# A change to a kernel

A Trainium2 kernel in raw Bass. Each change is traced through the code before it is run; then its result is given, and at the end why.

## The inputs

From the reference program:

~~~python
kernel_name = 'mk_rec_standalone_d1_rec_r8_f21417'
_drawn_inputs = setup_inputs
def setup_inputs(seed: int=0):
    np.random.seed(seed)
    _w = jnp.asarray
    def _rec_inputs():
        import jax
        import jax.numpy as jnp
        _rk = jax.random.key(seed)
        r_user_item_matrix = jax.random.uniform(jax.random.fold_in(_rk, 1), (2048, 750), jnp.float32, 0.0, 1)
        r_user_emb = -2.51807e-05 + 0.0199885 * jax.random.normal(jax.random.fold_in(_rk, 2), (2048, 64), jnp.float32)
        return (r_user_item_matrix, r_user_emb)
    r_user_item_matrix, r_user_emb = _rec_inputs()
    def _L0_rec_setup():
        import jax, jax.numpy as jnp
        import numpy as np
        U, I, F, H = (1000, 750, 128, 64)
        key = jax.random.key(seed)
        ks = jax.random.split(key, 7)
        return {'user_item_matrix': jax.random.uniform(ks[0], (U, I), dtype=jnp.float32), 'item_feature_matrix': jax.random.normal(ks[1], (I, F), dtype=jnp.float32), 'user_emb': jax.random.normal(ks[2], (U, H), dtype=jnp.float32) * 0.02, 'feat_w': jax.random.normal(ks[3], (F, H), dtype=jnp.float32) * (1.0 / np.sqrt(F)), 'feat_b': jax.random.normal(ks[4], (H,), dtype=jnp.float32) * 0.01, 'gcn_w': jax.random.normal(ks[5], (H, H), dtype=jnp.float32) * (1.0 / np.sqrt(H)), 'gcn_b': jax.random.normal(ks[6], (H,), dtype=jnp.float32) * 0.01}
    _L0_rec_all = _L0_rec_setup()
    _L0_rec_in = {k: v for k, v in _L0_rec_all.items() if k in ('item_feature_matrix', 'feat_w', 'feat_b', 'gcn_w', 'gcn_b')}
    del _L0_rec_all
    return {'r_user_item_matrix': r_user_item_matrix, 'r_user_emb': r_user_emb, 'L0_rec_item_feature_matrix': _L0_rec_in['item_feature_matrix'], 'L0_rec_feat_w': _L0_rec_in['feat_w'], 'L0_rec_feat_b': _L0_rec_in['feat_b'], 'L0_rec_gcn_w': _L0_rec_in['gcn_w'], 'L0_rec_gcn_b': _L0_rec_in['gcn_b']}
def setup_inputs(seed=0):
    import zlib
    import numpy as np
    out = dict(_drawn_inputs(seed))
    spreads = {}
    factors = {}
    for name, (base, spread) in spreads.items():
        noise = np.random.default_rng([zlib.crc32(name.encode()), seed]).standard_normal(out[name].shape)
        drawn = base * np.exp(spread * noise) if base else spread * noise
        out[name] = jnp.asarray(drawn.astype(out[name].dtype))
    for name, factor in factors.items():
        out[name] = (out[name] * factor).astype(out[name].dtype)
    return out
~~~

## The kernel

This version passes the check below.

~~~python
from contextlib import ExitStack
import concourse.bass as bass
from concourse import mybir
def lightgcn_scores(
    nc: bass.Bass,
    ratings: bass.AP,
    ratings_T: bass.AP,
    weights_emb_T: bass.AP,
    item_feat_T: bass.AP,
    small: bass.AP,
    scores: bass.AP,
):
    f32 = mybir.dt.float32
    ALU, ACT, AX = mybir.AluOpType, mybir.ActivationFunctionType, mybir.AxisListType
    P = 128
    USERS, ITEMS = ratings.shape
    H = 64
    TILES = USERS // P
    PAIRS = TILES // 2
    CH = 6
    IC = ITEMS // CH
    HALF = ITEMS // 2
    ONE = 32
    WIDE = ITEMS // 3
    EARLY, LATE = 4, TILES - 2
    LOADS = [(0, 1), (1, 1), (2, 1), (3, 1), (4, 2), (6, 2), (8, 2)] + [(t, 1) for t in range(10, TILES)]
    GROUPS = [(0,), (1,), (2, 3), (4, 5), (6,), (7,)]
    FLOOR = 1e-8
    R_dram = ratings.rearrange("(p t) i -> p t i", p=P)
    Y_dram = scores.rearrange("(p t) i -> p t i", p=P)
    Y_rows = scores.rearrange("(p t) i -> p (t i)", p=P)
    group_of = [next(g for g, pairs in enumerate(GROUPS) if j in pairs) for j in range(PAIRS)]
    def column_of(j):
        g = group_of[j]
        before = sum(len(GROUPS[k]) for k in range(g % 2, g, 2))
        return (before + GROUPS[g].index(j)) * P
    def load_of(t):
        return next(n for n, (first, k) in enumerate(LOADS) if first <= t < first + k)
    with ExitStack() as ctx:
        def sb(name, shape, dt=f32):
            return ctx.enter_context(nc.sbuf_tensor(name, shape, dt))
        def sem(name):
            return ctx.enter_context(nc.semaphore(name))
        R = sb("R", [P, TILES, ITEMS])
        RT = sb("RT", [P, PAIRS, CH, 2, P])
        Y = sb("Y", [P, TILES * ITEMS])
        S = sb("S", [P, small.shape[1]])
        ident, fwT, gb_row = S[:, 0:P], S[0:H, P:2 * P], S[:, 2 * P:2 * P + H]
        gb, fb = S[:, 2 * P + H:2 * P + H + 1], S[:, 2 * P + H + 1:2 * P + H + 2]
        WET = sb("WET", [P, P + PAIRS * P])
        WD, ET = WET[:, 0:P], WET[:, P:].rearrange("p (j n) -> p j n", j=PAIRS)
        FT = sb("FT", [P, ITEMS])
        zeros = sb("zeros", [P, 1], mybir.dt.bfloat16)
        ones = sb("ones", [P, ONE])
        FW = sb("FW", [P, H + 1])
        EW = sb("EW", [P, PAIRS, 2, H])
        XT = sb("XT", [P, HALF])
        half_neg = sb("half_neg", [P, TILES])
        rsum = sb("rsum", [P, TILES])
        rdeg = sb("rdeg", [P, TILES])
        du = sb("du", [P, TILES])
        sdeg = sb("sdeg", [P, TILES])
        duEW = sb("duEW", [P, TILES, H])
        bS = sb("bS", [P, TILES, H])
        Q = sb("Q", [P, TILES, H])
        csum = sb("csum", [3 * ONE, WIDE])
        cdeg = sb("cdeg", [IC, CH])
        di = sb("di", [IC, CH])
        Z = sb("Z", [IC, CH, H])
        V1 = sb("V1", [P, HALF])
        V2 = sb("V2", [P, HALF])
        V3 = sb("V3", [P, HALF])
        Vo = sb("Vo", [P, HALF])
        Vs = sb("Vs", [P, HALF])
        U = sb("U", [P, PAIRS, P])
        PB = [ctx.enter_context(nc.psum_tensor(f"PB{i}", [P, 512], f32)) for i in range(8)]
        B_U, B_G, B_X, B_CS, B_DI, B_CT, B_XT = (0, 1), 2, 3, 4, 5, 6, 7
        SLOTS = [(4, 5), (6, 7), (2, 3)]
        s_zeros, s_ones, s_half = sem("s_zeros"), sem("s_ones"), sem("s_half")
        s_small, s_feat = sem("s_small"), sem("s_feat")
        s_ET = [sem("s_ETa"), sem("s_ETb")]
        s_R = [sem(f"s_R{n}") for n in range(len(LOADS))]
        s_RT = [sem(f"s_RT{j}") for j in range(PAIRS)]
        s_fw_mm, s_fw, s_EW_mm, s_EW = (sem(f"s_{n}") for n in ("fw_mm", "fw", "EW_mm", "EW"))
        s_rsum, s_rdeg, s_du, s_duEW = (sem(f"s_{n}") for n in ("rsum", "rdeg", "du", "duEW"))
        s_sdeg, s_bS, s_Q, s_QP = (sem(f"s_{n}") for n in ("sdeg", "bS", "Q", "QP"))
        s_part, s_cs_mm, s_csum, s_ct, s_cdeg = (sem(f"s_{n}") for n in ("part", "cs_mm", "csum", "ct", "cdeg"))
        s_di, s_DI, s_Z = sem("s_di"), sem("s_DI"), sem("s_Z")
        s_X_mm, s_X, s_XT = sem("s_X_mm"), sem("s_X"), sem("s_XT")
        s_G, s_V1, s_V2, s_V3, s_Vo, s_Vs = (sem(f"s_{n}") for n in ("G", "V1", "V2", "V3", "Vo", "Vs"))
        s_U_mm, s_U = sem("s_U_mm"), sem("s_U")
        s_S = [sem("s_SA"), sem("s_SB")]
        s_Y = [sem("s_YA"), sem("s_YB")]
        s_stored = sem("s_stored")
        block = ctx.enter_context(nc.Block())
        def part(j):
            return Y[:, (8 + j) * ITEMS:(9 + j) * ITEMS]
        @block.sync
        def _(sp):
            half = P + PAIRS // 2 * P
            def load(n):
                t, k = LOADS[n]
                sp.dma_start(R[:, t:t + k, :], R_dram[:, t:t + k, :]).then_inc(s_R[n], 16)
            sp.dma_start(WET[:, 0:half], weights_emb_T[:, 0:half]).then_inc(s_ET[0], 16)
            load(0)
            load(1)
            sp.dma_start(WET[:, half:], weights_emb_T[:, half:]).then_inc(s_ET[1], 16)
            sp.dma_start(S[:, :], small).then_inc(s_small, 16)
            load(2)
            load(3)
            sp.dma_start(FT[:, :], item_feat_T).then_inc(s_feat, 16)
            for n in range(4, len(LOADS)):
                load(n)
            for j in range(PAIRS):
                sp.dma_start(RT[:, j, :, :, :], ratings_T[j]).then_inc(s_RT[j], 16)
            for j in range(PAIRS - 2):
                for s in range(2):
                    sp.wait_ge(s_Y[s], 2 * j + 2)
                sp.dma_start(Y_dram[:, 2 * j:2 * j + 2, :],
                             Y[:, 2 * j * ITEMS:(2 * j + 2) * ITEMS]).then_inc(s_stored, 16)
            for j in (PAIRS - 2, PAIRS - 1):
                first, middle = 2 * j * ITEMS, 2 * j * ITEMS + HALF
                for s in range(2):
                    sp.wait_ge(s_Y[s], 2 * j + 1)
                    at = first + 3 * HALF * s
                    sp.dma_start(Y_rows[:, at:at + HALF], Y[:, at:at + HALF]).then_inc(s_stored, 16)
                if j < PAIRS - 1:
                    for s in range(2):
                        sp.wait_ge(s_Y[s], 2 * j + 2)
                    sp.dma_start(Y_rows[:, middle:middle + ITEMS], Y[:, middle:middle + ITEMS]).then_inc(s_stored, 16)
            sp.wait_ge(s_Y[1], 2 * PAIRS)
            sp.dma_start(Y_rows[:, middle + HALF:middle + ITEMS],
                         Y[:, middle + HALF:middle + ITEMS]).then_inc(s_stored, 16)
            sp.wait_ge(s_stored, 16 * (PAIRS + 5))
        def scores_out(j, x, s):
            at = (2 * j + s) * ITEMS + (s ^ x) * HALF
            return Y[:, at:at + HALF]
        @block.scalar
        def _(act):
            for t in range(TILES):
                act.wait_ge(s_R[load_of(t)], 16)
                if t >= 8:
                    act.wait_ge(s_rsum, t - 7)
                nc.scalar.activation(Y[:, t % 8 * ITEMS:(t % 8 + 1) * ITEMS], R[:, t, :], ACT.Identity,
                                     accum_out=rsum[:, t:t + 1]).then_inc(s_rsum, 1)
            def propagated(g):
                first, k = GROUPS[g][0], len(GROUPS[g])
                at = column_of(first)
                act.wait_ge(s_U_mm, g + 1)
                nc.scalar.copy(U[:, first:first + k, :],
                               PB[B_U[g % 2]][:, at:at + k * P].rearrange("p (j u) -> p j u", u=P)).then_inc(s_U, 1)
            def evict(j, x):
                n = 2 * j + x
                act.wait_ge(s_S[0], n + 1)
                nc.scalar.activation(scores_out(j, x, 0), PB[SLOTS[n % 3][0]][:, 0:HALF], ACT.Copy,
                                     scale=du[:, 2 * j:2 * j + 1]).then_inc(s_Y[0], 1)
            act.wait_ge(s_du, PAIRS)
            act.wait_ge(s_rsum, TILES)
            propagated(0)
            act.wait_ge(s_V3, 1)
            nc.scalar.activation(Vo[:, :], V3[:, :], ACT.Identity, bias=gb).then_inc(s_Vo, 1)
            propagated(1)
            evict(0, 0)
            evict(0, 1)
            propagated(2)
            for j in (1, 2):
                evict(j, 0)
                evict(j, 1)
            propagated(3)
            for j in (3, 4):
                evict(j, 0)
                evict(j, 1)
            propagated(4)
            evict(5, 0)
            evict(5, 1)
            evict(6, 0)
            propagated(5)
            evict(6, 1)
            evict(7, 0)
            evict(7, 1)
            at = (TILES - 2) * ITEMS + HALF
            act.wait_ge(s_Y[0], 2 * PAIRS)
            nc.scalar.dma_start(Y_rows[:, at:at + HALF], Y[:, at:at + HALF]).then_inc(s_stored, 16)
        @block.gpsimd
        def _(pool):
            nc.gpsimd.memset(half_neg[:, :], -0.5).then_inc(s_half, 1)
            pool.wait_ge(s_half, 1)
            def inverse_roots(j):
                both = slice(2 * j, 2 * j + 2)
                pool.wait_ge(s_rsum, 2 * j + 2)
                nc.gpsimd.tensor_scalar(rdeg[:, both], rsum[:, both], 1.0, FLOOR, ALU.add, ALU.max).then_inc(s_rdeg, 1)
                pool.wait_ge(s_rdeg, j + 1)
                nc.gpsimd.tensor_tensor(du[:, both], rdeg[:, both], half_neg[:, 0:2], ALU.pow).then_inc(s_du, 1)
            def scaled(j):
                both = slice(2 * j, 2 * j + 2)
                pool.wait_ge(s_du, j + 1)
                pool.wait_ge(s_EW, j // 4 + 1)
                nc.gpsimd.tensor_tensor(duEW[:, both, :], EW[:, j, :, :], du[:, both].unsqueeze(2)
                                        .to_broadcast([P, 2, H]), ALU.mult).then_inc(s_duEW, 1)
            def degrees_scaled(n):
                tiles = slice(8 * n, 8 * n + 8)
                pool.wait_ge(s_du, 4 * n + 4)
                nc.gpsimd.tensor_tensor(sdeg[:, tiles], rdeg[:, tiles], du[:, tiles], ALU.mult).then_inc(s_sdeg, 1)
            def biased(tiles):
                nc.gpsimd.tensor_tensor(bS[:, tiles, :], gb_row.unsqueeze(1).to_broadcast([P, 8, H]),
                                        sdeg[:, tiles].unsqueeze(2).to_broadcast([P, 8, H]),
                                        ALU.mult).then_inc(s_bS, 1)
                pool.wait_ge(s_bS, 1)
                nc.gpsimd.tensor_tensor(Q[:, tiles, :], bS[:, tiles, :], duEW[:, tiles, :],
                                        ALU.add).then_inc(s_QP, 1)
            for j in range(4):
                inverse_roots(j)
                scaled(j)
            degrees_scaled(0)
            for j in range(4, PAIRS - 1):
                inverse_roots(j)
                scaled(j)
            inverse_roots(PAIRS - 1)
            pool.wait_ge(s_cdeg, 1)
            nc.gpsimd.tensor_tensor(di[:, :], cdeg[:, :], half_neg[0:IC, 0:CH], ALU.pow).then_inc(s_di, 1)
            scaled(PAIRS - 1)
            degrees_scaled(1)
            pool.wait_ge(s_small, 16)
            pool.wait_ge(s_sdeg, 2)
            pool.wait_ge(s_duEW, PAIRS)
            biased(slice(8, 16))
        @block.vector
        def _(dve):
            nc.vector.memset(zeros[:, :], 0.0).then_inc(s_zeros, 1)
            nc.vector.memset(ones[:, :], 1.0).then_inc(s_ones, 1)
            for k in range(2):
                dve.wait_ge(s_EW_mm, k + 1)
                nc.vector.tensor_copy(EW[:, 4 * k:4 * k + 4, :, :],
                                      PB[B_U[k]][:, :].rearrange("p (j s h) -> p j s h", s=2, h=H)).then_inc(s_EW, 1)
            dve.wait_ge(s_fw_mm, 1)
            nc.vector.tensor_copy(FW[:, :], PB[B_X][:, 0:H + 1]).then_inc(s_fw, 1)
            dve.wait_ge(s_X_mm, 1)
            dve.wait_ge(s_fw, 1)
            nc.vector.tensor_scalar(XT[:, :], PB[B_X][:, 0:HALF], FW[:, H:H + 1], None, ALU.add).then_inc(s_X, 1)
            for j in range(EARLY // 2, LATE // 2):
                for t in (2 * j, 2 * j + 1):
                    dve.wait_ge(s_R[load_of(t)], 16)
                nc.vector.reduce_sum(part(j - EARLY // 2), R[:, 2 * j:2 * j + 2, :].rearrange("p t i -> p i t"),
                                     AX.X).then_inc(s_part, 1)
            dve.wait_ge(s_small, 16)
            dve.wait_ge(s_sdeg, 1)
            dve.wait_ge(s_duEW, 4)
            for t in range(8):
                nc.vector.scalar_tensor_tensor(out=Q[:, t, :], in0=gb_row, scalar=sdeg[:, t:t + 1],
                                               in1=duEW[:, t, :], op0=ALU.mult, op1=ALU.add).then_inc(s_Q, 1)
            dve.wait_ge(s_cs_mm, 1)
            nc.vector.tensor_scalar(csum[:, :], PB[B_CS][0:3 * ONE, 0:WIDE], 1.0, FLOOR,
                                    ALU.add, ALU.max).then_inc(s_csum, 1)
            dve.wait_ge(s_ct, 1)
            nc.vector.tensor_copy(cdeg[:, :].rearrange("p (a k) -> p a k", k=2),
                                  PB[B_CT][0:IC, 0:2 * P].rearrange("p (k a r) -> p a k r", k=2, r=ONE)[:, 0:3, :, 0]
                                  ).then_inc(s_cdeg, 1)
            dve.wait_ge(s_di, 1)
            dve.wait_ge(s_XT, 1)
            nc.vector.tensor_tensor(Z[:, :, :].rearrange("p (b c) h -> p c b h", b=2),
                                    PB[B_XT][0:IC, 0:CH * H].rearrange("p (c b h) -> p c b h", b=2, h=H),
                                    di[:, :].rearrange("p (b c) -> p c b", b=2).unsqueeze(3)
                                    .to_broadcast([IC, CH // 2, 2, H]), ALU.mult).then_inc(s_Z, 1)
            dve.wait_ge(s_DI, 1)
            dve.wait_ge(s_X, 1)
            nc.vector.tensor_tensor(V1[:, :], PB[B_DI][:, 0:HALF], XT[:, :], ALU.mult).then_inc(s_V1, 1)
            dve.wait_ge(s_V1, 1)
            dve.wait_ge(s_G, 1)
            nc.vector.tensor_tensor(V2[:, :], PB[B_G][:, 0:HALF], V1[:, :], ALU.add).then_inc(s_V2, 1)
            dve.wait_ge(s_V2, 1)
            nc.vector.tensor_tensor(V3[:, :], PB[B_DI][:, 0:HALF], V2[:, :], ALU.mult).then_inc(s_V3, 1)
            dve.wait_ge(s_V3, 1)
            dve.wait_ge(s_small, 16)
            for s in range(2):
                own, other = slice(H * s, H * s + H), slice(H - H * s, 2 * H - H * s)
                nc.vector.tensor_scalar(Vs[other, :], V3[own, :], gb[own, :], None, ALU.add).then_inc(s_Vs, 1)
            dve.wait_ge(s_du, PAIRS)
            for j in range(PAIRS):
                for x in range(2):
                    n = 2 * j + x
                    dve.wait_ge(s_S[1], n + 1)
                    nc.vector.tensor_scalar(scores_out(j, x, 1), PB[SLOTS[n % 3][1]][:, 0:HALF],
                                            du[:, 2 * j + 1:2 * j + 2], None, ALU.mult).then_inc(s_Y[1], 1)
        @block.tensor
        def _(pe):
            def warm(columns):
                nc.tensor.matmul(PB[B_XT][:, 0:columns], zeros[:, :].to_broadcast([P, P]),
                                 zeros[:, :].to_broadcast([P, columns]), start=True, stop=True)
            def embed(k):
                pe.wait_ge(s_ET[0], 16)
                pe.wait_ge(s_ET[k], 16)
                for n in range(4):
                    last = nc.tensor.matmul(PB[B_U[k]][:, P * n:P * n + P], ET[:, 4 * k + n, :], WD,
                                            start=True, stop=True, skip_group_check=True)
                last.then_inc(s_EW_mm, 1)
            def feature_weights():
                pe.wait_ge(s_small, 16)
                nc.tensor.matmul(PB[B_X][:, 0:H], fwT, WD[0:H, 0:H], start=True, stop=True, skip_group_check=True)
                for b in range(2):
                    rows = slice(H * b, H * b + H)
                    last = nc.tensor.matmul(PB[B_X][rows, H:H + 1], WD[rows, rows], fb[rows, :],
                                            start=True, stop=True, skip_group_check=True)
                last.then_inc(s_fw_mm, 1)
            def aggregate(j, halves=(0, 1)):
                pe.wait_ge(s_duEW, j + 1)
                for t in (2 * j + s for s in halves):
                    pe.wait_ge(s_R[load_of(t)], 16)
                    for b in range(2):
                        last = nc.tensor.matmul(PB[B_G][H * b:H * b + H, 0:HALF], duEW[:, t, :],
                                                R[:, t, b * HALF:(b + 1) * HALF],
                                                start=(t == 0), stop=(t == TILES - 1))
                if j == PAIRS - 1:
                    last.then_inc(s_G, 1)
            def column_sums(source, first=False, final=False):
                for a in range(3):
                    last = nc.tensor.matmul(PB[B_CS][ONE * a:ONE * a + ONE, 0:WIDE], ones[:, :],
                                            source[:, WIDE * a:WIDE * a + WIDE], start=first, stop=final)
                if final:
                    last.then_inc(s_cs_mm, 1)
            def column_sums_of_part(n):
                pe.wait_ge(s_part, n + 1)
                column_sums(part(n))
            def column_sums_of_tile(t):
                pe.wait_ge(s_R[load_of(t)], 16)
                column_sums(R[:, t, :], first=(t == 0), final=(t == TILES - 1))
            def column_sums_by_item():
                pe.wait_ge(s_csum, 1)
                for k in range(2):
                    last = nc.tensor.transpose(PB[B_CT][0:IC, P * k:P * k + 3 * ONE], csum[:, IC * k:IC * k + IC],
                                               ident[0:3 * ONE, 0:3 * ONE])
                last.then_inc(s_ct, 1)
            def features():
                pe.wait_ge(s_feat, 16)
                pe.wait_ge(s_fw, 1)
                for b in range(2):
                    last = nc.tensor.matmul(PB[B_X][H * b:H * b + H, 0:HALF], FW[:, 0:H],
                                            FT[:, b * HALF:(b + 1) * HALF], start=True, stop=True)
                last.then_inc(s_X_mm, 1)
            def features_by_item():
                pe.wait_ge(s_X, 1)
                for c in range(CH // 2):
                    last = nc.tensor.transpose(PB[B_XT][0:IC, c * P:(c + 1) * P], XT[:, c * IC:(c + 1) * IC], ident)
                last.then_inc(s_XT, 1)
            def item_scales():
                pe.wait_ge(s_di, 1)
                for c in range(CH // 2):
                    for b in range(2):
                        k = CH // 2 * b + c
                        last = nc.tensor.matmul(PB[B_DI][H * b:H * b + H, c * IC:(c + 1) * IC],
                                                di[:, k:k + 1].to_broadcast([IC, H]), ident[0:IC, 0:IC],
                                                start=True, stop=True, skip_group_check=True)
                last.then_inc(s_DI, 1)
            def users_own(j):
                pe.wait_ge(s_EW, 2)
                if j < 4:
                    pe.wait_ge(s_Q, 2 * j + 2)
                else:
                    pe.wait_ge(s_QP, 1)
                nc.tensor.matmul(PB[B_U[group_of[j] % 2]][:, column_of(j):column_of(j) + P],
                                 Q[:, 2 * j:2 * j + 2, :].rearrange("p s h -> p (s h)"), ident,
                                 start=(j < 2), stop=False, is_transpose=True, skip_group_check=True)
            def propagate(g):
                pairs = GROUPS[g]
                first, k = pairs[0], len(pairs)
                bank, at = PB[B_U[g % 2]], column_of(first)
                if g >= 2:
                    pe.wait_ge(s_U, g - 1)
                for j in pairs:
                    if j >= 4:
                        users_own(j)
                    pe.wait_ge(s_RT[j], 16)
                for c in range(CH):
                    for s in range(2):
                        last = nc.tensor.matmul(bank[H * s:H * s + H, at:at + k * P], Z[:, c, :],
                                                RT[0:IC, first:first + k, c, s, :],
                                                start=False, stop=(c == CH - 1), skip_group_check=True)
                last.then_inc(s_U_mm, 1)
            def score(j, units=(0, 1)):
                pe.wait_ge(s_U, group_of[j] + 1)
                for x in units:
                    n = 2 * j + x
                    if n == 0:
                        pe.wait_ge(s_Vo, 1)
                    if n == 1:
                        pe.wait_ge(s_Vs, 2)
                    for s in range(2):
                        if n >= 3:
                            pe.wait_ge(s_Y[s], n - 2)
                        rows = slice(H * s, H * s + H)
                        nc.tensor.matmul(PB[SLOTS[n % 3][s]][:, 0:HALF], U[rows, j, :],
                                         (Vs if x else Vo)[rows, :], start=True, stop=True).then_inc(s_S[s], 1)
            pe.wait_ge(s_zeros, 1)
            for _ in range(8):
                warm(4 * P)
            embed(0)
            pe.wait_ge(s_ones, 1)
            column_sums_of_tile(0)
            column_sums_of_tile(1)
            embed(1)
            feature_weights()
            column_sums_of_tile(2)
            aggregate(0)
            column_sums_of_tile(3)
            features()
            aggregate(1)
            features_by_item()
            for j in range(2, 5):
                column_sums_of_part(j - 2)
                aggregate(j)
            column_sums_of_part(3)
            aggregate(5, (0,))
            column_sums_of_tile(TILES - 2)
            column_sums_of_part(4)
            column_sums_of_tile(TILES - 1)
            aggregate(5, (1,))
            column_sums_by_item()
            aggregate(6)
            for j in range(4):
                users_own(j)
            item_scales()
            aggregate(PAIRS - 1)
            pe.wait_ge(s_Z, 1)
            propagate(0)
            propagate(1)
            score(0)
            propagate(2)
            score(1)
            score(2)
            propagate(3)
            score(3)
            score(4)
            propagate(4)
            score(5)
            score(6, (0,))
            propagate(5)
            score(6, (1,))
            score(7)
def kernel(r_user_item_matrix, r_user_emb, L0_rec_item_feature_matrix, L0_rec_feat_w, L0_rec_feat_b,
           L0_rec_gcn_w, L0_rec_gcn_b):
    import numpy as np
    import concourse.bacc as bacc
    from concourse.bass_utils import run_bass_kernel_spmd
    ratings, emb, feats, feat_w, feat_b, gcn_w, gcn_b = (
        np.asarray(a) for a in (r_user_item_matrix, r_user_emb, L0_rec_item_feature_matrix, L0_rec_feat_w,
                                L0_rec_feat_b, L0_rec_gcn_w, L0_rec_gcn_b))
    users, items = ratings.shape
    hidden = emb.shape[1]
    by_tile = ratings.reshape(128, 8, 2, 6, items // 6)
    ratings_T = np.zeros((8, 128, 6, 2, 128), dtype=ratings.dtype)
    ratings_T[:, 0:items // 6] = by_tile.transpose(1, 4, 3, 2, 0)
    emb_T = emb.reshape(128, 8, 2, hidden).transpose(2, 3, 1, 0).reshape(2 * hidden, users // 2)
    weights = np.zeros((2 * hidden, 2 * hidden), dtype=ratings.dtype)
    weights[0:hidden, 0:hidden] = weights[hidden:, hidden:] = gcn_w
    weights_emb_T = np.concatenate([weights, emb_T], axis=1)
    small = np.zeros((128, 2 * 128 + hidden + 2), dtype=ratings.dtype)
    small[:, 0:128] = np.eye(128)
    small[0:hidden, 128:256] = feat_w.T
    small[:, 256:256 + hidden] = np.tile(gcn_b, (128, 1))
    small[:, 256 + hidden] = np.tile(gcn_b, 2)
    small[:, 257 + hidden] = np.tile(feat_b, 2)
    arrays = {"ratings": ratings, "ratings_T": ratings_T, "weights_emb_T": weights_emb_T, "item_feat_T": feats.T, "small": small}
    arrays = {name: np.ascontiguousarray(a) for name, a in arrays.items()}
    nc = bacc.Bacc("TRN2", target_bir_lowering=False, num_devices=1)
    args = [nc.dram_tensor(name, a.shape, mybir.dt.from_np(a.dtype), kind="ExternalInput").ap()
            for name, a in arrays.items()]
    out = nc.dram_tensor("scores", (users, items), mybir.dt.float32, kind="ExternalOutput").ap()
    lightgcn_scores(nc, *args, out)
    result = run_bass_kernel_spmd(nc, [arrays], core_ids=[0])
    return result.results[0]["scores"]
~~~

## The check

Each version is built for the chip and then run in the instruction-level simulator with its race detector on. The run must end, and the outputs must be finite and agree with the reference within bounds. A version can fail by a data race, a semaphore race, a deadlock, NaN or inf, wrong values, a read of memory that it has not written, or a refusal by the build. The simulator fills memory that was never written with NaN and refuses most reads of bytes that still belong to an earlier tile. The race detector takes semaphore waits and drains, with what follows from them, as order. Queue order serves between TensorE's matmuls and transposes, except in the row-tile case below; on another engine it does not order a compute instruction's write after an earlier compute instruction's read, whatever the distance. It also counts as data races, when nothing orders them, two engines on one PSUM bank and 32-partition quadrant, reads included; two matmuls from different row tiles of one tiling mode into one bank and quadrant; and two Pool instructions in which different Q7 cores both read or both write the same 16 partitions, the cores being counted from each operand's start partition. A wait on an engine's compute instruction covers its earlier compute instructions. Most reads of SBUF or PSUM bytes last written under another tensor's name are refused, padding included.

## Change 1, to the kernel above

~~~diff
--- before.py
+++ after.py
@@ -8,6 +8,7 @@
     weights_emb_T: bass.AP,
     item_feat_T: bass.AP,
     small: bass.AP,
+    item_places: bass.AP,
     scores: bass.AP,
 ):
     f32 = mybir.dt.float32
@@ -21,9 +22,9 @@
     IC = ITEMS // CH
     HALF = ITEMS // 2
     ONE = 32
-    WIDE = ITEMS // 3
+    STRIPES, STEP = P // ONE, IC // 4
     EARLY, LATE = 4, TILES - 2
-    LOADS = [(0, 1), (1, 1), (2, 1), (3, 1), (4, 2), (6, 2), (8, 2)] + [(t, 1) for t in range(10, TILES)]
+    LOADS = [(t, 1) for t in range(TILES)]
     GROUPS = [(0,), (1,), (2, 3), (4, 5), (6,), (7,)]
     FLOOR = 1e-8
     R_dram = ratings.rearrange("(p t) i -> p t i", p=P)
@@ -54,7 +55,8 @@
         ones = sb("ones", [P, ONE])
         FW = sb("FW", [P, H + 1])
         EW = sb("EW", [P, PAIRS, 2, H])
-        XT = sb("XT", [P, HALF])
+        XT = sb("XT", [P, CH // 2 * P])
+        XN = sb("XN", [P, HALF])
         half_neg = sb("half_neg", [P, TILES])
         rsum = sb("rsum", [P, TILES])
         rdeg = sb("rdeg", [P, TILES])
@@ -63,10 +65,11 @@
         duEW = sb("duEW", [P, TILES, H])
         bS = sb("bS", [P, TILES, H])
         Q = sb("Q", [P, TILES, H])
-        csum = sb("csum", [3 * ONE, WIDE])
-        cdeg = sb("cdeg", [IC, CH])
-        di = sb("di", [IC, CH])
-        Z = sb("Z", [IC, CH, H])
+        spread = sb("spread", [P, IC])
+        csum = sb("csum", [P, CH, ONE])
+        cdeg = sb("cdeg", [P, CH])
+        di = sb("di", [P, CH])
+        Z = sb("Z", [P, CH, H])
         V1 = sb("V1", [P, HALF])
         V2 = sb("V2", [P, HALF])
         V3 = sb("V3", [P, HALF])
@@ -74,7 +77,7 @@
         Vs = sb("Vs", [P, HALF])
         U = sb("U", [P, PAIRS, P])
         PB = [ctx.enter_context(nc.psum_tensor(f"PB{i}", [P, 512], f32)) for i in range(8)]
-        B_U, B_G, B_X, B_CS, B_DI, B_CT, B_XT = (0, 1), 2, 3, 4, 5, 6, 7
+        B_U, B_G, B_X, B_CS, B_DI, B_XT = (0, 1), 2, 3, 4, 5, 7
         SLOTS = [(4, 5), (6, 7), (2, 3)]
         s_zeros, s_ones, s_half = sem("s_zeros"), sem("s_ones"), sem("s_half")
         s_small, s_feat = sem("s_small"), sem("s_feat")
@@ -84,7 +87,8 @@
         s_fw_mm, s_fw, s_EW_mm, s_EW = (sem(f"s_{n}") for n in ("fw_mm", "fw", "EW_mm", "EW"))
         s_rsum, s_rdeg, s_du, s_duEW = (sem(f"s_{n}") for n in ("rsum", "rdeg", "du", "duEW"))
         s_sdeg, s_bS, s_Q, s_QP = (sem(f"s_{n}") for n in ("sdeg", "bS", "Q", "QP"))
-        s_part, s_cs_mm, s_csum, s_ct, s_cdeg = (sem(f"s_{n}") for n in ("part", "cs_mm", "csum", "ct", "cdeg"))
+        s_part, s_cs_mm, s_csum, s_cdeg = (sem(f"s_{n}") for n in ("part", "cs_mm", "csum", "cdeg"))
+        s_spread, s_duEW_last, s_XN = sem("s_spread"), sem("s_duEW_last"), sem("s_XN")
         s_di, s_DI, s_Z = sem("s_di"), sem("s_DI"), sem("s_Z")
         s_X_mm, s_X, s_XT = sem("s_X_mm"), sem("s_X"), sem("s_XT")
         s_G, s_V1, s_V2, s_V3, s_Vo, s_Vs = (sem(f"s_{n}") for n in ("G", "V1", "V2", "V3", "Vo", "Vs"))
@@ -111,6 +115,7 @@
             sp.dma_start(FT[:, :], item_feat_T).then_inc(s_feat, 16)
             for n in range(4, len(LOADS)):
                 load(n)
+            sp.dma_start(spread[:, :], item_places).then_inc(s_spread, 16)
             for j in range(PAIRS):
                 sp.dma_start(RT[:, j, :, :, :], ratings_T[j]).then_inc(s_RT[j], 16)
             for j in range(PAIRS - 2):
@@ -143,6 +148,9 @@
                     act.wait_ge(s_rsum, t - 7)
                 nc.scalar.activation(Y[:, t % 8 * ITEMS:(t % 8 + 1) * ITEMS], R[:, t, :], ACT.Identity,
                                      accum_out=rsum[:, t:t + 1]).then_inc(s_rsum, 1)
+            act.wait_ge(s_X, 1)
+            act.wait_ge(s_fw, 1)
+            nc.scalar.activation(XN[:, :], PB[B_X][:, 0:HALF], ACT.Identity, bias=FW[:, H:H + 1]).then_inc(s_XN, 1)
             def propagated(g):
                 first, k = GROUPS[g][0], len(GROUPS[g])
                 at = column_of(first)
@@ -217,12 +225,12 @@
                 scaled(j)
             inverse_roots(PAIRS - 1)
             pool.wait_ge(s_cdeg, 1)
-            nc.gpsimd.tensor_tensor(di[:, :], cdeg[:, :], half_neg[0:IC, 0:CH], ALU.pow).then_inc(s_di, 1)
-            scaled(PAIRS - 1)
+            nc.gpsimd.tensor_tensor(di[:, :], cdeg[:, :], half_neg[:, 0:CH], ALU.pow).then_inc(s_di, 1)
             degrees_scaled(1)
             pool.wait_ge(s_small, 16)
             pool.wait_ge(s_sdeg, 2)
-            pool.wait_ge(s_duEW, PAIRS)
+            pool.wait_ge(s_duEW, PAIRS - 1)
+            pool.wait_ge(s_duEW_last, 1)
             biased(slice(8, 16))
         @block.vector
         def _(dve):
@@ -236,7 +244,11 @@
             nc.vector.tensor_copy(FW[:, :], PB[B_X][:, 0:H + 1]).then_inc(s_fw, 1)
             dve.wait_ge(s_X_mm, 1)
             dve.wait_ge(s_fw, 1)
-            nc.vector.tensor_scalar(XT[:, :], PB[B_X][:, 0:HALF], FW[:, H:H + 1], None, ALU.add).then_inc(s_X, 1)
+            items = PB[B_X][:, 0:HALF]
+            nc.vector.tensor_scalar(XT[:, :].rearrange("p (c a r) -> p c a r", a=STRIPES, r=ONE),
+                                    bass.AP(items.tensor, items.offset,
+                                            [list(items.ap[0]), [IC, CH // 2], [STEP, STRIPES], [1, ONE]]),
+                                    FW[:, H:H + 1], None, ALU.add).then_inc(s_X, 1)
             for j in range(EARLY // 2, LATE // 2):
                 for t in (2 * j, 2 * j + 1):
                     dve.wait_ge(s_R[load_of(t)], 16)
@@ -245,25 +257,30 @@
             dve.wait_ge(s_small, 16)
             dve.wait_ge(s_sdeg, 1)
             dve.wait_ge(s_duEW, 4)
-            for t in range(8):
-                nc.vector.scalar_tensor_tensor(out=Q[:, t, :], in0=gb_row, scalar=sdeg[:, t:t + 1],
-                                               in1=duEW[:, t, :], op0=ALU.mult, op1=ALU.add).then_inc(s_Q, 1)
+            def own(tiles):
+                for t in tiles:
+                    nc.vector.scalar_tensor_tensor(out=Q[:, t, :], in0=gb_row, scalar=sdeg[:, t:t + 1],
+                                                   in1=duEW[:, t, :], op0=ALU.mult, op1=ALU.add).then_inc(s_Q, 1)
+            own(range(0, 4))
             dve.wait_ge(s_cs_mm, 1)
-            nc.vector.tensor_scalar(csum[:, :], PB[B_CS][0:3 * ONE, 0:WIDE], 1.0, FLOOR,
-                                    ALU.add, ALU.max).then_inc(s_csum, 1)
-            dve.wait_ge(s_ct, 1)
-            nc.vector.tensor_copy(cdeg[:, :].rearrange("p (a k) -> p a k", k=2),
-                                  PB[B_CT][0:IC, 0:2 * P].rearrange("p (k a r) -> p a k r", k=2, r=ONE)[:, 0:3, :, 0]
-                                  ).then_inc(s_cdeg, 1)
+            nc.vector.transpose(csum[:, :, :].rearrange("p k q -> p (k q)"),
+                                PB[B_CS][:, 0:CH * ONE]).then_inc(s_csum, 1)
+            dve.wait_ge(s_csum, 1)
+            nc.vector.tensor_scalar(cdeg[:, :], csum[:, :, 0], 1.0, FLOOR, ALU.add, ALU.max).then_inc(s_cdeg, 1)
+            last = slice(TILES - 2, TILES)
+            dve.wait_ge(s_du, PAIRS)
+            nc.vector.tensor_tensor(duEW[:, last, :], EW[:, PAIRS - 1, :, :], du[:, last].unsqueeze(2)
+                                    .to_broadcast([P, 2, H]), ALU.mult).then_inc(s_duEW_last, 1)
             dve.wait_ge(s_di, 1)
             dve.wait_ge(s_XT, 1)
             nc.vector.tensor_tensor(Z[:, :, :].rearrange("p (b c) h -> p c b h", b=2),
-                                    PB[B_XT][0:IC, 0:CH * H].rearrange("p (c b h) -> p c b h", b=2, h=H),
+                                    PB[B_XT][:, 0:CH * H].rearrange("p (c b h) -> p c b h", b=2, h=H),
                                     di[:, :].rearrange("p (b c) -> p c b", b=2).unsqueeze(3)
-                                    .to_broadcast([IC, CH // 2, 2, H]), ALU.mult).then_inc(s_Z, 1)
+                                    .to_broadcast([P, CH // 2, 2, H]), ALU.mult).then_inc(s_Z, 1)
+            own(range(4, 8))
             dve.wait_ge(s_DI, 1)
-            dve.wait_ge(s_X, 1)
-            nc.vector.tensor_tensor(V1[:, :], PB[B_DI][:, 0:HALF], XT[:, :], ALU.mult).then_inc(s_V1, 1)
+            dve.wait_ge(s_XN, 1)
+            nc.vector.tensor_tensor(V1[:, :], PB[B_DI][:, 0:HALF], XN[:, :], ALU.mult).then_inc(s_V1, 1)
             dve.wait_ge(s_V1, 1)
             dve.wait_ge(s_G, 1)
             nc.vector.tensor_tensor(V2[:, :], PB[B_G][:, 0:HALF], V1[:, :], ALU.add).then_inc(s_V2, 1)
@@ -301,9 +318,11 @@
                     last = nc.tensor.matmul(PB[B_X][rows, H:H + 1], WD[rows, rows], fb[rows, :],
                                             start=True, stop=True, skip_group_check=True)
                 last.then_inc(s_fw_mm, 1)
-            def aggregate(j, halves=(0, 1)):
-                pe.wait_ge(s_duEW, j + 1)
-                for t in (2 * j + s for s in halves):
+            def aggregate(j):
+                pe.wait_ge(s_duEW, min(j + 1, PAIRS - 1))
+                if j == PAIRS - 1:
+                    pe.wait_ge(s_duEW_last, 1)
+                for t in (2 * j, 2 * j + 1):
                     pe.wait_ge(s_R[load_of(t)], 16)
                     for b in range(2):
                         last = nc.tensor.matmul(PB[B_G][H * b:H * b + H, 0:HALF], duEW[:, t, :],
@@ -312,9 +331,10 @@
                 if j == PAIRS - 1:
                     last.then_inc(s_G, 1)
             def column_sums(source, first=False, final=False):
-                for a in range(3):
-                    last = nc.tensor.matmul(PB[B_CS][ONE * a:ONE * a + ONE, 0:WIDE], ones[:, :],
-                                            source[:, WIDE * a:WIDE * a + WIDE], start=first, stop=final)
+                chunks = source.rearrange("p (k i) -> p k i", k=CH)
+                for a in range(STRIPES):
+                    last = nc.tensor.matmul(PB[B_CS][ONE * a:ONE * a + ONE, 0:CH * ONE], ones[:, :],
+                                            chunks[:, :, STEP * a:STEP * a + ONE], start=first, stop=final)
                 if final:
                     last.then_inc(s_cs_mm, 1)
             def column_sums_of_part(n):
@@ -323,12 +343,6 @@
             def column_sums_of_tile(t):
                 pe.wait_ge(s_R[load_of(t)], 16)
                 column_sums(R[:, t, :], first=(t == 0), final=(t == TILES - 1))
-            def column_sums_by_item():
-                pe.wait_ge(s_csum, 1)
-                for k in range(2):
-                    last = nc.tensor.transpose(PB[B_CT][0:IC, P * k:P * k + 3 * ONE], csum[:, IC * k:IC * k + IC],
-                                               ident[0:3 * ONE, 0:3 * ONE])
-                last.then_inc(s_ct, 1)
             def features():
                 pe.wait_ge(s_feat, 16)
                 pe.wait_ge(s_fw, 1)
@@ -339,15 +353,16 @@
             def features_by_item():
                 pe.wait_ge(s_X, 1)
                 for c in range(CH // 2):
-                    last = nc.tensor.transpose(PB[B_XT][0:IC, c * P:(c + 1) * P], XT[:, c * IC:(c + 1) * IC], ident)
+                    last = nc.tensor.transpose(PB[B_XT][:, c * P:(c + 1) * P], XT[:, c * P:(c + 1) * P], ident)
                 last.then_inc(s_XT, 1)
             def item_scales():
                 pe.wait_ge(s_di, 1)
+                pe.wait_ge(s_spread, 16)
                 for c in range(CH // 2):
                     for b in range(2):
                         k = CH // 2 * b + c
                         last = nc.tensor.matmul(PB[B_DI][H * b:H * b + H, c * IC:(c + 1) * IC],
-                                                di[:, k:k + 1].to_broadcast([IC, H]), ident[0:IC, 0:IC],
+                                                di[:, k:k + 1].to_broadcast([P, H]), spread[:, :],
                                                 start=True, stop=True, skip_group_check=True)
                 last.then_inc(s_DI, 1)
             def users_own(j):
@@ -366,13 +381,13 @@
                 if g >= 2:
                     pe.wait_ge(s_U, g - 1)
                 for j in pairs:
-                    if j >= 4:
+                    if j >= 2:
                         users_own(j)
                     pe.wait_ge(s_RT[j], 16)
                 for c in range(CH):
                     for s in range(2):
                         last = nc.tensor.matmul(bank[H * s:H * s + H, at:at + k * P], Z[:, c, :],
-                                                RT[0:IC, first:first + k, c, s, :],
+                                                RT[:, first:first + k, c, s, :],
                                                 start=False, stop=(c == CH - 1), skip_group_check=True)
                 last.then_inc(s_U_mm, 1)
             def score(j, units=(0, 1)):
@@ -404,21 +419,17 @@
             features()
             aggregate(1)
             features_by_item()
-            for j in range(2, 5):
+            for j in range(2, 6):
                 column_sums_of_part(j - 2)
                 aggregate(j)
-            column_sums_of_part(3)
-            aggregate(5, (0,))
             column_sums_of_tile(TILES - 2)
             column_sums_of_part(4)
             column_sums_of_tile(TILES - 1)
-            aggregate(5, (1,))
-            column_sums_by_item()
             aggregate(6)
-            for j in range(4):
+            for j in range(2):
                 users_own(j)
+            aggregate(PAIRS - 1)
             item_scales()
-            aggregate(PAIRS - 1)
             pe.wait_ge(s_Z, 1)
             propagate(0)
             propagate(1)
@@ -447,7 +458,12 @@
     hidden = emb.shape[1]
     by_tile = ratings.reshape(128, 8, 2, 6, items // 6)
     ratings_T = np.zeros((8, 128, 6, 2, 128), dtype=ratings.dtype)
-    ratings_T[:, 0:items // 6] = by_tile.transpose(1, 4, 3, 2, 0)
+    item_places = np.zeros((128, items // 6), dtype=ratings.dtype)
+    item_of = np.arange(items // 6)
+    stripe = np.minimum(item_of // 31, 3)
+    place = 32 * stripe + item_of - 31 * stripe
+    ratings_T[:, place] = by_tile.transpose(1, 4, 3, 2, 0)
+    item_places[place, item_of] = 1
     emb_T = emb.reshape(128, 8, 2, hidden).transpose(2, 3, 1, 0).reshape(2 * hidden, users // 2)
     weights = np.zeros((2 * hidden, 2 * hidden), dtype=ratings.dtype)
     weights[0:hidden, 0:hidden] = weights[hidden:, hidden:] = gcn_w
@@ -458,7 +474,8 @@
     small[:, 256:256 + hidden] = np.tile(gcn_b, (128, 1))
     small[:, 256 + hidden] = np.tile(gcn_b, 2)
     small[:, 257 + hidden] = np.tile(feat_b, 2)
-    arrays = {"ratings": ratings, "ratings_T": ratings_T, "weights_emb_T": weights_emb_T, "item_feat_T": feats.T, "small": small}
+    arrays = {"ratings": ratings, "ratings_T": ratings_T, "weights_emb_T": weights_emb_T, "item_feat_T": feats.T, "small": small,
+              "item_places": item_places}
     arrays = {name: np.ascontiguousarray(a) for name, a in arrays.items()}
     nc = bacc.Bacc("TRN2", target_bir_lowering=False, num_devices=1)
     args = [nc.dram_tensor(name, a.shape, mybir.dt.from_np(a.dtype), kind="ExternalInput").ap()
~~~

### Trace

1. The diff in order.
- Signature and `kernel()`: new input `item_places`, [128,125].
- Constants: `WIDE` goes; `STRIPES, STEP` = 4, 31. `LOADS` becomes 16 single tiles.
- Buffers: XT [128,384], new XN [128,375], spread [128,125], csum [128,6,32]; cdeg, di and Z on 128 partitions.
- Bank 6 loses its B_CT use. `s_ct` goes; `s_spread`, `s_duEW_last`, `s_XN` come.
- SP: loads spread. ACT: writes XN from bank 3.
- Pool: di on 128 partitions; `scaled(7)` removed.
- DVE: striped XT, `own(0..3)`, transpose of bank 4, cdeg, duEW 14-15, Z, `own(4..7)`, V1 from XN.
- PE: column sums in 4 stripes, no `column_sums_by_item`, 128-wide transposes, `item_scales` through spread, `users_own(2,3)` moved into `propagate(2)`, K=128 in propagate, reordered main list.
- Host: ratings_T rows are scattered by `place`.

2. Host layout. Stripe a covers items 31a to 31a+31 of a chunk. Item 0 has place 0, item 30 place 30, item 31 place 32, item 62 place 64, item 93 place 96. For item 124, `np.minimum(item_of // 31, 3)` gives 3, and place is 96+124-93 = 127. Places 31, 63 and 95 are unused: they are duplicates of items 31, 62 and 93. `ratings_T[:, place]` has shape (8,125,6,2,128), the shape of `by_tile.transpose(1,4,3,2,0)`. The spare rows stay zero. The argument order ends small, item_places, scores, as in the signature.

3. Loads. `load(0)` to `load(3)` and `range(4, 16)` issue each tile once; `s_R` has 16 members. `load_of(t)` = t. Each DMA has its own semaphore.

4. Space. R 48000, RT 49152, Y 48000, together 145152. S, WET, FT: 8896. EW, duEW, bS, Q, U: 20480. XT and XN: 3036. spread, csum, Z: 2804. The five V buffers: 7500. The rest is under 1 KiB. The total is near 188.9 kB against about 212.9 kB usable. It fits.

5. Column sums. The moving operand `chunks[:, :, STEP * a:STEP * a + ONE]` is [128,6,32], 192 columns; at a=3 it covers 93 to 125 exclusive, inside 125. The outputs are partitions 0, 32, 64 and 96 of bank 4. Is a start of 96 legal? The Trainium skill's TensorE page lists output starts 0/32/64/96, and describes sixteen-tile packing. Its remark on a quadrant 3 bug concerns `xbus_sel`, which this code does not set. All four have K=128, so they share the row position and differ in column tile only; different quadrants are separate. `first` occurs at tile 0 in each quadrant, and clears just that quadrant's bits. Tiles 0-3, then parts 0-3 (tiles 4-11), tile 14, part 4 (tiles 12, 13), tile 15 with `final`: every tile once, and the increment comes last.

6. The DVE transpose. After `wait_ge(s_cs_mm, 1)` it reads bank 4, [128,192], all written, and writes fp32 csum [128,192] in SBUF. Both dims divide by 32. The VectorE page gives independently transposed 32×32 blocks, which is what is needed: bank element (32a+q, 32k+i) holds the sum of item 31a+i of chunk k for any q, and lands at csum[32a+i, k, q]. Column q=0 is the degree at place 32a+i. An fp32 PSUM source is not listed as forbidden; reads of PSUM of any dtype are allowed. `wait_ge(s_csum, 1)` orders the read-back. Duplicates get finite real degrees.

7. Striped XT. The hand-built access has steps [125,3],[31,4],[1,32] from column 0; the last element is 250+93+31 = 374, inside the 375 written by `features()`. The partition entry is reused. The output of 384 columns is covered fully, so PE's transposes read no unwritten column. The Trainium skill's rule on partitions from dim 0 is kept. Three free dims fit a 4-D pattern.

8. XN on ACT. It reads bank 3 after `s_X` 1, so after the DVE read, and after `s_fw`. Does anything write bank 3 beside it? The next write is the score of n=2, slot (2,3). PE has by then waited `s_Vo`, which ACT increments after XN. Closed. V1 waits `s_XN` and reads full XN. XN stays in natural item order, matching bank 5.

9. item_scales. `di[:, k:k+1].to_broadcast([P, H])` against spread sums 128 terms with a single 1 per column: di at place(item). The spare places are finite and multiplied by zero. `s_spread` 16 is waited.

10. Z and propagate. Transposes fill bank 7 columns 0-383 on 128 partitions; Z reads (c b h) = 3·2·64 = 384. k = 3b+c agrees with di and ratings_T. Z is finite on spare rows, and RT is zero there, so K=128 adds nothing wrong.

11. Is the last duEW ordered? DVE reads EW, which DVE itself wrote with no direct wait. `wait_ge(s_du, PAIRS)` is met by Pool's `inverse_roots(7)`, issued after `scaled(4)` passed `wait_ge(s_EW, 2)`. So EW's copies are complete transitively. Readers: `aggregate(7)` and Pool's `biased` both wait `s_duEW_last`. `s_duEW` now ends at 7, and `min(j + 1, PAIRS - 1)` asks at most 7; Pool asks 7. `degrees_scaled(1)` still waits `s_du` 8.

12. Accumulation of banks 0 and 1. `users_own(0)` and `(1)` start with clearing, after `s_EW` 2. `users_own(2)` now comes after `propagate(0)`, start=False, at columns 128-255. Are the bits there clear? `propagate(0)` wrote columns 0-127 only, so the fp32 transpose overwrites, then sums accumulate. Pair 3 has columns 256-383. The bank conflict with ACT's `propagated(0)` closes because `wait_ge(s_U, 1)` stands before the loop in `propagate(2)`. Bank 1 with group 3 waits `s_U` 2. `s_Q`: users 0 and 1 need 2 and 4, given by `own(range(0, 4))`; users 2 and 3 need 6 and 8, given by the second call.

13. Cycles. PE ends column sums without needing cdeg; `aggregate(6)` needs `s_duEW` 7, given by Pool before its `s_cdeg` wait. DVE: cs_mm, csum, cdeg, then `s_du` 8 (Pool's last root comes before that same wait), duEW_last. PE's `aggregate(7)` goes on, then `item_scales` with `s_di`. For Z, DVE needs `s_di`, and `s_XT`, which was issued long before. `own(4..7)`, then `s_DI`, `s_XN`, `s_G`. ACT's XN needs only `s_X`, `s_fw` and its tiles. No loop.

14. Slots. Banks 4 and 5 at n=0 come behind `s_Vo`, which follows V3, csum and both reads of bank 5. Bank 7 at n=1 comes behind `s_Vs`, after Z. Bank 2 at n=2 is behind V2. Bank 6 has no former reader. In DVE's function, `own` is rebound to a slice only after both calls.

15. Pool. di, cdeg and half_neg all start at partition 0, so each core keeps its own partitions; half_neg was waited.

16. No fault remains. The riskiest new access is the DVE block transpose of bank 4, with the sums written at partition 96; `wait_ge(s_cs_mm, 1)` orders it and the 32-wide stripes make its layout right. A residual risk is a builder limit on that form. The forecast is a pass.

Verdict before the run: it passes the check (chance of passing: 84 in 100).

### Result

The version passed the check. It also gave the right result on a Trainium2 chip.

## Why change 1 passed

A near version failed with a data race:

~~~text
PsumBankConflict: PSUM bank conflict (core 0): Activation READ(PB3) and the earlier DVE READ(PB3) both use PSUM bank 3, partitions 0-31, and nothing orders them: the earlier instruction is DVE instruction #6 and engine Activation is only synchronized with DVE instructions through #5.
[cut]
~~~

From that version to this one:

~~~diff
--- before.py
+++ after.py
@@ -149,5 +149,5 @@
                 nc.scalar.activation(Y[:, t % 8 * ITEMS:(t % 8 + 1) * ITEMS], R[:, t, :], ACT.Identity,
                                      accum_out=rsum[:, t:t + 1]).then_inc(s_rsum, 1)
-            act.wait_ge(s_X_mm, 1)
+            act.wait_ge(s_X, 1)
             act.wait_ge(s_fw, 1)
             nc.scalar.activation(XN[:, :], PB[B_X][:, 0:HALF], ACT.Identity, bias=FW[:, H:H + 1]).then_inc(s_XN, 1)
~~~

The riskiest place is the new ACT read of `PB[B_X]`, bank 3, into XN. DVE reads the same columns for XT, so two engines share one bank and its quadrants.

`act.wait_ge(s_X, 1)` keeps it right: only DVE's XT instruction increments `s_X`, so ACT starts after that read. `s_fw` covers the FW bias. The next writer of bank 3 is the score of n=2, which PE issues after `wait_ge(s_Vo, 1)`, and ACT increments `s_Vo` after XN.

The near version waited for `s_X_mm`, which PE increments when the products are written. ACT then knew DVE only through `s_fw`. The message says so: synchronized through #5, while DVE instruction #6 also reads PB3. Counting two memsets, two EW copies and the FW copy makes XT the sixth. Its rule, that two engines on one bank and quadrant need an order even when both read, comes from the check and the message. The Trainium skill's PSUM page agrees: such reads, when they come at the same time, raise `PSUM_COLLISION` and mostly return wrong data. The near version on a chip is not run.

The block transpose of bank 4 holds too: each 32-row stripe carries identical column sums, and `wait_ge(s_cs_mm, 1)` orders it.

The trace in hindsight. The forecast was right. Step 8 decided it: it put XN after `s_X`, "so after the DVE read", and followed bank 3 to the n=2 score through `s_Vo`. The near version's message confirms that this wait is needed. 

Step 5 passed partition 96 by reading the quadrant 3 remark as one about `xbus_sel`, and step 6 accepted an fp32 PSUM source for the DVE transpose because it was not forbidden. Step 5 also had the page's list of output starts, 0/32/64/96; step 6 rested partly on a missing rule. The build and the right result on the chip settle these forms for this kernel, including the "builder limit" left open in step 16.

To carry over. When a change gives a second engine its own read of a PSUM bank, check that it is ordered against the first engine's read as well as after the matmul that filled the bank; two engines' reads of one bank and quadrant also conflict when nothing orders them.
